# A change to a kernel

A Trainium2 kernel in raw Bass. Each change is traced through the code before it is run; then its result is given, and at the end why.

## The inputs

From the reference program:

~~~python
kernel_name = 'mk_seq_postln_d2_jaxref_r8_4bdee6'
~~~

The reference program's inputs, by name, type and shape:

~~~text
L0_attn_x: float32 [8, 256, 256]
L0_attn_Wq: float32 [16, 128, 256]
L0_attn_Wk: float32 [16, 128, 256]
L0_attn_Wv: float32 [16, 128, 256]
L0_ffn_router_w: float32 [256, 16]
L0_ffn_router_b: float32 [16]
L0_ffn_expert_w: float32 [256, 256]
L0_ffn_expert_b: float32 [256]
L1_attn_W: float32 [512, 256]
L1_attn_b: float32 [512]
L1_ffn_rms_weight: float32 [256]
L1_ffn_router_w: float32 [256, 8]
L1_ffn_w_gate: float32 [8, 256, 128]
L1_ffn_w_up: float32 [8, 256, 128]
L1_ffn_w_down: float32 [8, 128, 256]
L1_ffn_sw_gate: float32 [256, 128]
L1_ffn_sw_up: float32 [256, 128]
L1_ffn_sw_down: float32 [128, 256]
~~~

## The kernel

This version passes the check below. Parts that the changes do not touch are left out, as marked.

~~~python
from contextlib import ExitStack
import concourse.bass as bass
from concourse import mybir
F32 = mybir.dt.float32
BF16 = mybir.dt.bfloat16
I32 = mybir.dt.int32
F32R = mybir.dt.float32r
ACT = mybir.ActivationFunctionType
ALU = mybir.AluOpType
AX = mybir.AxisListType
P = 128
NB, T, C = 8, 256, 256
TT = T // P
NT = NB * TT
HC = 128
NH, HD = 16, 8
PAIRS = NH // 2
SLOTS = 6
KS = SLOTS * HD
KM = KS + 3
# ... lines 21 to 28 left out
VB = 4
LAG = 3
VW = 32
NEG = -1.0e30
SCALE = float(HD) ** -0.5
# ... lines 34 to 41 left out
QT = NT // Q
QN = QT * P
# ... lines 44 to 47 left out
def program(nc, x_in, Wq, Wk, Wv, r0_w, r0_b, e0_w, e0_b, W1, b1, rms_w, r1_w, w_gate, w_up, w_down,
            sw_gate, sw_up, sw_down, out):
    with ExitStack() as whole:
# ... lines 51 to 53 left out
        m.x = keep("x", [P, NT, C])
        m.xT = keep("xT", [P, 2, NB * T])
# ... lines 56 to 58 left out
        m.same = keep("same", [P, NB, E0], BF16)
        m.before = keep("before", [P, NB, E0], BF16)
        m.ones = keep("ones", [P, P])
        m.e0w = keep("e0w", [P, 2, C])
        m.e0b = keep("e0b", [P, C])
        m.w1_nat = keep("w1_nat", [P, 4, C])
# ... lines 65 to 73 left out
def attention(nc, m, x_in, Wq, Wk, Wv, r0_w, r0_b, e0_w, e0_b, W1, b1, rms_w, r1_w, w_gate, w_up, w_down,
              sw_gate, sw_up, sw_down):
    with ExitStack() as ctx:
        x, xT, sg, ident, half_neg = m.x, m.xT, m.sg, m.ident, m.half_neg
        def sb(name, shape, dt=F32):
            return ctx.enter_context(nc.sbuf_tensor(name, shape, dt))
        def psum(name, shape, dt=F32):
            return ctx.enter_context(nc.psum_tensor(name, shape, dt))
        def sem(name):
            return ctx.enter_context(nc.semaphore(name))
        def at_least(eng, s, n):
            if n > 0:
                eng.wait_ge(s, n)
# ... lines 87 to 91 left out
        stacks = sb("stacks", [P, 2, 2, TT, NH, 64], BF16)
# ... lines 93 to 95 left out
        qT = sb("qT", [P, 2, 2, PAIRS, T], BF16)
        vaug = sb("vaug", [P, VB, TT, NH, VW])
# ... lines 98 to 104 left out
        attn = sb("attn", [P, TT, 2, PAIRS, HD])
# ... lines 106 to 114 left out
        abank = [psum(f"abank{i}", [P, 512]) for i in range(2)]
        bbank = [psum(f"bbank{i}", [P, 512]) for i in range(3)]
        obank = psum("obank", [P, 512])
        ld_w = sem("ld_w")
        ld_x = [sem(f"ld_x{b}") for b in range(NB)]
        consts = sem("consts")
        wT_ps, wT_sb = sem("wT_ps"), sem("wT_sb")
        inT_ps, inT_sb = sem("inT_ps"), sem("inT_sb")
        qkv_ps, part_a, part_r, part_b, parts = sem("qkv_ps"), sem("part_a"), sem("part_r"), sem("part_b"), sem("parts")
        fill_ps, k_sb, q_sb = sem("fill_ps"), sem("k_sb"), sem("q_sb")
        a_ps, a_max = sem("a_ps"), sem("a_max")
        nm_tok, nmT_ps, nmT_sb, nm_rows = sem("nm_tok"), sem("nmT_ps"), sem("nmT_sb"), sem("nm_rows")
        b_ps, b_exp, b_cut, pv_ps, o_sb = sem("b_ps"), sem("b_exp"), sem("b_cut"), sem("pv_ps"), sem("o_sb")
        ot_ps = sem("ot_ps")
        ln_mv, ln_rs, ln_x = sem("ln_mv"), sem("ln_rs"), sem("ln_x")
# ... lines 130 to 135 stand in the diff
            return [0 <= s + ahead[n] < NB for n in range(MISC)]
        NMT, QKV0, QKV1, FILL2, FILL3, XT, LG, OT0, OT1, FILL0, FILL1, INT = range(MISC)
        ahead = {NMT: -1, QKV0: 1, QKV1: 1, FILL2: 0, FILL3: 0, XT: -3, LG: -3, OT0: -2, OT1: -2, FILL0: 1,
                 FILL1: 1, INT: 2}
        fills = [FILL0, FILL1, FILL2, FILL3]
        emptied = {NMT: (nmT_sb, 1, 1), OT0: (o_div, 2, 1), OT1: (o_div, 2, 2), INT: (inT_sb, 1, 1),
                   QKV0: (part_r, 2, 1), QKV1: (part_r, 2, 2), XT: (xT_sb, 1, 1),
                   LG: (lg_in, 1, 1), FILL0: (q_sb, 8, 2), FILL1: (q_sb, 8, 4),
                   FILL2: (q_sb, 8, 6), FILL3: (q_sb, 8, 8)}
        def chunk(k):
            u, c = divmod(k, 6)
            js = range(4) if c < 2 else (range(0, 2) if c < 4 else range(2, 4))
            return u, c, c % 2, [4 * u + j for j in js]
        def fill_view(b, f):
            return misc[fills[f] % 2][:, :].bitcast(BF16).rearrange("p (a r t) -> p a r t", a=2, r=2)
        block = ctx.enter_context(nc.Block())
        @block.sync
        def _(sp):
            sp.dma_start(x[:, 0:TT, :], x_in[0].rearrange("(n p) c -> p n c", p=P)).then_inc(ld_x[0], 16)
            for i, w in enumerate((Wq, Wk, Wv)):
                sp.dma_start(w_nat[:, i, :], w[:, 0:HD, 0:HC]).then_inc(ld_w, 16)
# ... lines 157 to 171 left out
            for dst, src in later:
                sp.dma_start(dst, src, allow_slow_non_contiguous=True).then_inc(ld_later, 16)
            for b in range(NB):
                sp.wait_ge(nmT_sb, b + 1)
                for par in range(2):
                    sp.dma_start(qT[64 * par + KS:64 * par + KM, b % 2, par, :, :],
                                 nmT[24 * par:24 * par + 24, :]
                                 ).then_inc(nm_rows, 16)
            sp.wait_ge(ld_later, 16 * len(later))
        N_LDW = 16 * (3 + 2)
        @block.gpsimd
        def _(pool):
            pool.memset(ident[:, :], 0.0).then_inc(pool_c, 1)
            pool.memset(ident_b[:, :], 0.0).then_inc(pool_c, 1)
            pool.memset(causal[:, :, :], 0.0).then_inc(pool_c, 1)
            pool.memset(half_neg[:, :], -0.5).then_inc(pool_c, 1)
            pool.wait_ge(pool_c, 4)
            for one in (ident, ident_b):
                pool.affine_select(out=one[:, :], in_=one[:, :], compare_op=ALU.not_equal, fill=1.0, base=0,
# ... lines 191 to 196 stand in the diff
                pool.wait_ge(masks, c + 1)
                pool.affine_select(out=m.same[:, 0, :], in_=m.same[:, 0, :], compare_op=ALU.not_equal, fill=1.0,
                                   base=-E0 * c, pattern=[[-1, E0]], channel_multiplier=1).then_inc(masks, 1)
            pool.wait_ge(masks, NB + 1)
            pool.tensor_copy(m.same[:, 1:, :], m.same[:, 0:1, :].to_broadcast([P, NB - 1, E0])).then_inc(masks, 1)
            pool.wait_ge(masks, NB + 2)
            pool.affine_select(out=m.before[:, :, :], in_=m.same[:, :, :], compare_op=ALU.is_gt, fill=0.0, base=0,
                               pattern=[[E0, NB], [0, E0]], channel_multiplier=-1).then_inc(masks, 1)
            def cut(b, u, lo, hi):
                pool.wait_ge(b_exp, 12 * b + 6 * u + hi)
                w = P if lo == 0 else T
                part = probs[:, u, lo:hi, :].rearrange("p c (h t) -> p (c h) t", t=w)[:, :, 0:P]
                pool.affine_select(out=part, in_=part, compare_op=ALU.is_ge, fill=0.0, base=0,
                                   pattern=[[0, 8], [1, P]], channel_multiplier=-1).then_inc(b_cut, 1)
            def add_attn(b):
                for t in range(TT):
                    pool.wait_ge(o_div, TT * b + t + 1)
                    xv = x[:, TT * b + t, 0:HC].rearrange("p (r a d) -> p a r d", a=2, d=HD)
                    pool.tensor_tensor(xv, xv, attn[:, t, :, :, :], ALU.add).then_inc(added, 1)
            def scales(b):
                pool.wait_ge(ln_mv, b + 1)
                at_least(pool, ln_x, TT * b)
# ... lines 219 to 232 left out
                    cut(s - 1, 1, 0, 2)
        N_CONST = 3
        @block.scalar
        def _(act):
            act.wait_ge(wT_ps, 1)
            act.copy(wT[:, :], misc[0][:, 0:3 * P]).then_inc(wT_sb, 1)
            def nmT_out(b):
                act.wait_ge(nmT_ps, b + 1)
                at_least(act, nm_rows, 32 * b)
                act.copy(nmT[:, :], misc[NMT % 2][:, :].bitcast(BF16)[0:48, 0:T]).then_inc(nmT_sb, 1)
            def inT_out(b):
                act.wait_ge(inT_ps, b + 1)
                act.copy(in_T[:, b % 2, :], misc[INT % 2][:, 0:T]).then_inc(inT_sb, 1)
            def qkv_out(b, t):
# ... lines 247 to 253 stand in the diff
                         bank[:, 2 * P:3 * P].rearrange("p (h d) -> p h d", d=HD)).then_inc(act_c, 1)
                if b >= 2 and t == 0:
                    act.wait_ge(fill_ps, 4 * (b - 1))
                act.copy(stacks[:, b % 2, :, t, :, 0:HD],
                         bank[:, 0:2 * P].rearrange("p (a h d) -> p a h d", a=2, d=HD)).then_inc(part_a, 1)
            def exps(b, k):
                n = 12 * b + k
                u = k // 6
                act.wait_ge(b_ps, n + 1)
                if k % 6 == 0:
                    at_least(act, pv_ps, 2 * b + u - 1)
                act.activation(probs[:, u, k % 6, :], bbank[n % 3][:, :], ACT.Exp, scale=SCALE).then_inc(b_exp, 1)
            def o_out(b, u):
                act.wait_ge(pv_ps, 2 * b + u + 1)
                if u == 0:
                    at_least(act, ot_ps, TT * (b - 1))
                act.copy(oT[:, b % 2, u, :, :], obank[:, :].rearrange("p (a t) -> p a t", a=2)).then_inc(o_sb, 1)
            def xT_out(b):
                act.wait_ge(xT_ps, b + 1)
                act.copy(xT[:, :, b * T:(b + 1) * T],
                         misc[XT % 2][:, :].rearrange("p (k t) -> p k t", k=2)).then_inc(xT_sb, 1)
            def fill_out(b, f):
# ... lines 276 to 278 left out
                act.copy(kT[:, b % 2, 2 * f:2 * f + 2, :], fill_view(b, f)[:, 1]).then_inc(k_sb, 1)
# ... lines 280 to 288 left out
            for s in range(-2, NB + 3):
                def has(n):
                    return uses(s)[n]
                for k in range(12):
# ... lines 293 to 297 left out
                    elif k in (1, 2) and has(QKV0):
                        qkv_out(s + 1, k - 1)
                    elif k in (3, 4) and has(FILL2):
                        fill_out(s, k - 1)
                    elif k == 5 and has(XT):
                        xT_out(s - 3)
                    elif k in FILL_SLOTS and has(FILL0):
                        fill_out(s + 1, FILL_SLOTS.index(k))
                    elif k == 11 and has(INT):
                        inT_out(s + 2)
                    b, kb = (s - 2, k + 12 - LAG) if k < LAG else (s - 1, k - LAG)
                    if 0 <= b < NB:
                        exps(b, kb)
                    if k == V1_SLOTS[1] and has(OT0):
                        o_out(s - 2, 1)
                    if k == 11 and has(NMT):
                        o_out(s - 1, 0)
                    if k == 8 and has(LG):
                        lg_out(s - 3)
        @block.vector
        def _(dve):
            ticks = [0]
            def tick(ins):
# ... lines 321 to 333 stand in the diff
                n = 12 * b + k
                u, c, par, pairs = chunk(k)
                t = 0 if c < 2 else 1
                dve.wait_ge(a_ps, n + 1)
                if k == 0:
                    at_least(dve, nm_tok, b)
                dve.tensor_reduce(mx[:, t, par, pairs[0]:pairs[-1] + 1],
                                  abank[n % 2][:, :].rearrange("p (h s) -> p h s", h=len(pairs)), AX.X,
                                  ALU.max).then_inc(a_max, 1)
            def neg_max(b):
                dve.wait_ge(a_max, 12 * (b + 1))
                at_least(dve, nmT_ps, b)
                v = tick(dve.tensor_scalar(nm[:, :, :, 0, :], mx[:, :, :, :], -1.0, None, ALU.mult))
                for i in range(2):
                    dve.wait_ge(dve_c, v)
                    src = mx if i == 0 else nmr
                    v = tick(dve.scalar_tensor_tensor(
                        nmr[:, :, :, :].rearrange("p t a r -> p (t a) r"),
                        src[:, :, :, :].rearrange("p t a r -> p (t a) r"), -1.0 if i == 0 else 1.0,
                        nm[:, :, :, i, :].rearrange("p t a r -> p (t a) r"), ALU.mult, ALU.subtract))
# ... lines 354 to 359 left out
            def qk_rest(b, t):
                dve.wait_ge(part_a, TT * b + t + 1)
                at_least(dve, parts, TT * (b - 1) + t + 1)
                dve.tensor_tensor(rest[:, t, :].rearrange("p (a h d) -> p a h d", a=2, d=HD),
                                  misc[(QKV0 + t) % 2][:, 0:2 * P].rearrange("p (a h d) -> p a h d", a=2, d=HD),
                                  stacks[:, b % 2, :, t, :, 0:HD], ALU.subtract).then_inc(part_r, 1)
            def qk_parts(b, t):
                stack = stacks[:, b % 2]
                q, k = stack[:, 0, t, :, :], stack[:, 1, t, :, :]
                first = stack[:, :, t, :, 0:HD]
                dve.wait_ge(part_r, TT * b + t + 1)
                dve.tensor_copy(rest_b[:, t, :], rest[:, t, :]).then_inc(part_b, 1)
                dve.tensor_copy(q[:, :, HD:3 * HD].rearrange("p h (i d) -> p h i d", i=2),
                                     first[:, 0].unsqueeze(2).to_broadcast([P, NH, 2, HD]))
                dve.tensor_copy(k[:, :, 3 * HD:4 * HD], first[:, 1])
                dve.tensor_copy(k[:, :, 5 * HD:6 * HD], first[:, 1])
                dve.wait_ge(part_b, TT * b + t + 1)
                sec = rest_b[:, t, :].rearrange("p (a h d) -> p a h d", a=2, d=HD)
                rst = rest[:, t, :].rearrange("p (a h d) -> p a h d", a=2, d=HD)
                dve.tensor_copy(stack[:, :, t, :, 4 * HD:5 * HD], sec)
                dve.tensor_copy(q[:, :, 3 * HD:4 * HD], sec[:, 0])
                dve.tensor_copy(k[:, :, HD:2 * HD], sec[:, 1])
                dve.tensor_tensor(q[:, :, 5 * HD:6 * HD], rst[:, 0], sec[:, 0], ALU.subtract)
                dve.tensor_tensor(k[:, :, 2 * HD:3 * HD], rst[:, 1], sec[:, 1], ALU.subtract).then_inc(parts, 1)
            def fill_out(b, f):
# ... lines 385 to 387 left out
                for par in range(2):
                    rows = slice(64 * par, 64 * par + 64)
                    dve.wait_ge(k_sb, 4 * b + f + 1)
                    dve.tensor_copy(qT[rows, b % 2, par, 2 * f:2 * f + 2, :], fill_view(b, f)[rows, 0]
                                    ).then_inc(q_sb, 1)
            def residual(b, t):
# ... lines 394 to 396 left out
                at_least(dve, o_div, tile)
                v = tick(dve.reciprocal(rden[:, :], o[:, :, HD]))
                dve.wait_ge(dve_c, v)
                at_least(dve, added, tile - 1)
                dve.tensor_tensor(attn[:, t, :, :, :].rearrange("p a r d -> p (a r) d"), o[:, :, 0:HD],
                                  rden[:, :].unsqueeze(2).to_broadcast([P, NH, HD]), ALU.mult
                                  ).then_inc(o_div, 1)
            def statistics(b):
# ... lines 405 to 407 left out
                at_least(dve, ln_x, TT * b)
# ... lines 409 to 414 left out
            def softmax_a(b):
                dve.wait_ge(lg_ps, b + 1)
                at_least(dve, lg_exp, b)
# ... lines 418 to 423 left out
                dve.tensor_tensor(lg[:, :, :], lg[:, :, :], lgm[:, :].unsqueeze(2).to_broadcast([P, TT, E0]),
                                  ALU.subtract).then_inc(lg_sub, 1)
# ... lines 426 to 453 left out
                        residual(s - 2, RES_SLOTS.index(k))
                    if k == 9 and has(LG):
                        softmax_b(s - 3)
                    if k == STAT_SLOT and has(OT0):
                        statistics(s - 2)
        @block.tensor
        def _(pe):
            pe.wait_ge(consts, N_CONST)
            pe.wait_ge(ld_w, N_LDW)
            for i in range(3):
                mm = pe.transpose(misc[0][:, i * P:(i + 1) * P], w_nat[:, i, :], ident[:, :])
            mm.then_inc(wT_ps, 1)
            pe.wait_ge(wT_sb, 1)
            def scores_a(b, k):
# ... lines 468 to 473 stand in the diff
                at_least(pe, a_max, n - 1)
                w = P if c < 2 else T
                t = 0 if c < 2 else 1
                pe.matmul(bank[:, :].rearrange("p (h s) -> p h s", h=len(pairs))[:, :, w - P:w], ident_b[:, :],
                          causal[:, 0:len(pairs), :], start=True, stop=False, skip_group_check=True)
                for j, pair in enumerate(pairs):
                    mm = pe.matmul(bank[:, j * w:(j + 1) * w], qT[:, b % 2, par, pair, t * P:(t + 1) * P],
                                   kT[:, b % 2, pair, 0:w], start=False, stop=True, skip_group_check=True)
                mm.then_inc(a_ps, 1)
            def scores_b(b, k):
                n = 12 * b + k
                u, c, par, pairs = chunk(k)
                bank = bbank[n % 3]
                if k == 0:
                    pe.wait_ge(nm_rows, 32 * (b + 1))
                at_least(pe, b_exp, n - 2)
                w, t0, s0 = (P, P, P) if c < 2 else (T, 0, 0)
                for j, pair in enumerate(pairs):
                    mm = pe.matmul(bank[:, j * w:(j + 1) * w], kT[:, b % 2, pair, s0:s0 + P],
                                   qT[:, b % 2, par, pair, t0:T], start=True, stop=True)
                mm.then_inc(b_ps, 1)
            def values(b, u, par):
                if par == 0:
                    pe.wait_ge(b_cut, 4 * b + 2 * u + 2)
                    at_least(pe, o_sb, 2 * b + u)
                if True:
                    for j in range(4):
                        h = 8 * u + 2 * j + par
                        pe.matmul(obank[32 * j:32 * j + 32, par * T:(par + 1) * T], vaug[:, b % VB, 0, h, :],
                                  probs[:, u, 2 + 2 * (j // 2) + par, (j % 2) * T:(j % 2 + 1) * T],
                                  start=True, stop=False)
                    for j in range(4):
                        h = 8 * u + 2 * j + par
                        mm = pe.matmul(obank[32 * j:32 * j + 32, par * T + P:(par + 1) * T], vaug[:, b % VB, 1, h, :],
                                       probs[:, u, par, j * P:(j + 1) * P], start=False, stop=True)
                if par == 1:
                    mm.then_inc(pv_ps, 1)
# ... lines 511 to 516 left out
            def nm_rows_T(b):
                free_bank(b - ahead[NMT], NMT)
                pe.wait_ge(nm_tok, b + 1)
                for t in range(TT):
                    mm = pe.transpose(misc[NMT % 2][:, :].bitcast(BF16)[0:48, t * P:(t + 1) * P],
                                      nm[:, t, :, :, :].rearrange("p a i r -> p (a i r)"), ident_b[:, :])
                mm.then_inc(nmT_ps, 1)
            def o_T(b, t):
# ... lines 525 to 527 left out
                for par in range(2):
                    for u in range(2):
                        g = par * 2 + u
                        mm = pe.transpose(misc[(OT0 + t) % 2][:, g * P:(g + 1) * P],
                                          oT[:, b % 2, u, par, t * P:(t + 1) * P], ident[:, :])
                mm.then_inc(ot_ps, 1)
            def in_tr(b):
                free_bank(b - ahead[INT], INT)
                pe.wait_ge(ld_x[b], 16)
                for t in range(TT):
                    mm = pe.transpose(misc[INT % 2][:, t * P:(t + 1) * P], x[:, TT * b + t, 0:HC], ident[:, :])
                mm.then_inc(inT_ps, 1)
# ... lines 540 to 544 left out
            def fill(b, f):
# ... lines 546 to 548 left out
                for a in range(2):
                    for r in range(2):
                        for t in range(TT):
                            pair = 2 * f + r
                            mm = pe.transpose(view[:, a, r, t, :],
                                              stacks[:, b % 2, a, t, 2 * pair:2 * pair + 2, :].rearrange("p h d -> p (h d)"),
                                              ident_b[:, :])
                mm.then_inc(fill_ps, 1)
            def x_T(b):
                free_bank(b - ahead[XT], XT)
                pe.wait_ge(ln_x, TT * (b + 1))
                for k in range(2):
                    for t in range(TT):
                        mm = pe.transpose(misc[XT % 2][:, (k * TT + t) * P:(k * TT + t + 1) * P],
                                          x[:, TT * b + t, k * P:(k + 1) * P], ident[:, :])
                mm.then_inc(xT_ps, 1)
            def logits(b):
                free_bank(b - ahead[LG], LG)
                pe.wait_ge(xT_sb, b + 1)
                for t in range(TT):
                    for k in range(2):
                        mm = pe.matmul(misc[LG % 2][:, t * E0:(t + 1) * E0],
                                       xT[:, k, (TT * b + t) * P:(TT * b + t + 1) * P], r0w[:, k, :],
                                       start=(k == 0), stop=(k == 1))
                mm.then_inc(lg_ps, 1)
            for s in range(-2, NB + 3):
                def has(n):
                    return uses(s)[n]
                for k in range(12):
# ... lines 578 to 581 left out
                    elif k in (1, 2) and has(QKV0):
                        qkv(s + 1, k - 1)
                    elif k in (3, 4) and has(FILL2):
                        fill(s, k - 1)
                    elif k == 5 and has(XT):
                        x_T(s - 3)
                    elif k == 6 and has(LG):
# ... lines 589 to 602 left out
def rest_of_layers(nc, m, out):
    with ExitStack() as ctx:
        x, xT, sg, ident, half_neg = m.x, m.xT, m.sg, m.ident, m.half_neg
        def sb(name, shape, dt=F32):
            return ctx.enter_context(nc.sbuf_tensor(name, shape, dt))
        def psum(name, shape, dt=F32):
            return ctx.enter_context(nc.psum_tensor(name, shape, dt))
        def sem(name):
            return ctx.enter_context(nc.semaphore(name))
        def at_least(eng, s, n):
            if n > 0:
                eng.wait_ge(s, n)
        w_lo = sb("w_lo", [P, 3, E1 + 1, 2, FF])
        w_hi = sb("w_hi", [P, 3, E1 + 1, 2, FF])
        r1_hi = sb("r1_hi", [P, 2, E1])
        r1_lo = sb("r1_lo", [P, 2, E1])
        prob = sb("prob", [P, 2, P])
        over = sb("over", [P, 2, P])
        tie = sb("tie", [P, 2, P])
        nth = sb("nth", [P, 2, P])
        cand = sb("cand", [P, 1], I32)
        flip = sb("flip", [P, 1], I32)
        cnt = sb("cnt", [P, 3], BF16)
        lim = sb("lim", [P, 2])
# ... lines 627 to 633 stand in the diff
            gate = first.enter_context(nc.sbuf_tensor("gate", [P, Q, 2, QN], F32))
            val = first.enter_context(nc.sbuf_tensor("val", [P, Q, 2, QN], F32))
        hT_hi = sb("hT_hi", [P, Q, 2, QN])
        hT_lo = sb("hT_lo", [P, Q, 2, QN])
        bst = sb("bst2", [P, NT, 6])
        mv = sb("mv2", [P, NT, 2])
        rstd = sb("rstd2", [P, NT])
        shift = sb("shift2", [P, NT])
        sq = sb("sq", [P, C])
        ss = sb("ss", [P, NT])
        rr = sb("rr", [P, NT])
        xr = sb("xr", [P, QT, C])
        lg1 = sb("lg1", [P, QT, E1])
        red = sb("red", [P, QT])
        p1 = sb("p1", [P, QT, E1])
        top = sb("top", [P, QT, E1])
        w1 = sb("w1", [P, NT, E1])
        half = sb("half", [P, 2, QN])
        act_in = sb("act_in", [P, 2, QN])
        act_hi = sb("act_hi", [P, 2, QN])
        act_lo = sb("act_lo", [P, 2, QN])
        tr = [psum(f"tr{i}", [P, 512]) for i in range(2)]
        mm = [psum(f"mm{i}", [P, 512]) for i in range(4)]
        zb, gb, ub = mm[0:2], mm[2], mm[3]
        dn = [psum(f"dn{i}", [P, 512]) for i in range(2)]
        y0_ok = sem("y0_ok")
        pr_ps, pr_sb, w1_ps, w1_sb = sem("pr_ps"), sem("pr_sb"), sem("w1_ps"), sem("w1_sb")
        cand_ok, counted, totals = sem("cand_ok"), sem("counted"), sem("totals")
        y0_ps, y0_sb = sem("y0_ps"), sem("y0_sb")
        chosen, g_ps, g_sb = sem("chosen"), sem("g_ps"), sem("g_sb")
        ln_mv = [sem(f"ln{i}_mv") for i in range(3)]
        ln_rs = [sem(f"ln{i}_rs") for i in range(3)]
        rr_ok = sem("rr_ok")
        ln_dve = [sem(f"ln{i}_dve") for i in range(3)]
        ln_act = [sem(f"ln{i}_act") for i in range(3)]
        x2_ps, x2_sb = sem("x2_ps"), sem("x2_sb")
        z_ps, z_sb, g_ok, scanned, h_ps, h_add = (sem("z_ps"), sem("z_sb"), sem("g_ok"), sem("scanned"),
                                                  sem("h_ps"), sem("h_add"))
        sq_ok, ms_ok, xr_ok, xr_ps, hT_ok = sem("sq_ok"), sem("ms_ok"), sem("xr_ok"), sem("xr_ps"), sem("hT_ok")
        lg_ps, lg_rd, lg_sub, lg_exp, w_ok = sem("lg1_ps"), sem("lg1_rd"), sem("lg1_sub"), sem("lg1_exp"), sem("w_ok")
# ... lines 674 to 679 stand in the diff
        def row(weights, r):
            return weights[:, r % 3, r // 3].rearrange("p k f -> p (k f)")
        (ADD, NORM, TURN, LIN0, LIN1, SCAN, HID, NORM1, RMS, TURN1, ROUTE0, ROUTE1) = range(12)
        STAGES = 12
        steps = []
        for t in range(FIRST_EXPERT + Q * EX + 2):
            stages = [(t - b, q) for q, b in enumerate(BEGIN) if 0 <= t - b < STAGES]
            steps.append((t - FIRST_EXPERT, stages))
        tr_uses = []
        for _, stages in steps:
# ... lines 690 to 696 stand in the diff
            if k == 0:
                return pe.wait_ge(g_sb, 1)
            before = tr_uses[:k] if i == 0 else [u for u in tr_uses[:k] if u[0] != ROUTE0]
            if not before:
                return pe.wait_ge(g_sb, 1)
            pg, pq = before[-1]
            if pg == ROUTE0:
                pe.wait_ge(lg_sub, pq + 1)
            else:
                pe.wait_ge(tr_read[pg], 2 * pq + i + 1)
        def follow(emit_stage, emit_expert):
            for i, stages in steps:
                if 0 <= i <= Q * EX + 1:
                    emit_expert(i, lambda: [emit_stage(g, q) for g, q in stages])
# ... lines 711 to 736 left out
        def _(pool):
            def add_bias(i):
                pool.wait_ge(y0_sb, i + 1)
                yv = y0[:, 2 * i:2 * i + 2, :]
                pool.tensor_tensor(yv, yv, m.e0b[:, :].unsqueeze(1).to_broadcast([P, 2, C]), ALU.add
                                   ).then_inc(y0_ok, 1)
            for r in range(BITS):
                if r < 3 * EX:
                    pool.wait_ge(whi_ok, r + 1)
                    pool.tensor_tensor(row(w_lo, r).bitcast(F32R), row(m.w, r), row(w_hi, r), ALU.subtract
# ... lines 747 to 766 left out
            def stage(g, q):
                if g == ADD:
                    scales(0, q)
                elif g in (LIN0, LIN1):
                    sigmoid(q, g - LIN0)
                elif g == HID:
                    scales(1, q)
                elif g == RMS:
                    over_rms(q)
            def expert(i, side):
                if i < Q * EX:
                    pool.wait_ge(hi_ok, i + 1)
                    at_least(pool, dn_ps, 2 * (i - 1))
                    for h in range(2):
                        at = slice(h * QN // 2, (h + 1) * QN // 2)
                        pool.tensor_tensor(act_lo[:, i % 2, at].bitcast(F32R), act_in[:, i % 2, at], act_hi[:, i % 2, at],
                                           ALU.subtract).then_inc(lo_ok, 1)
                if i > 0 and i % EX == 0:
                    scales(2, i // EX - 1)
                side()
            follow(stage, expert)
        @block.scalar
# ... lines 789 to 795 stand in the diff
                act.copy(y0[:, 2 * i:2 * i + 2, :], mm[i % 4][:, :].rearrange("p (n c) -> p n c", n=2)
                         ).then_inc(y0_sb, 1)
            act.wait_ge(act_c, 1)
# ... lines 799 to 805 stand in the diff
                               scale=0.5).then_inc(z_sb, 1)
                act.wait_ge(z_ps, 4 * q + 2 * k + 2)
                act.activation(val[:, q, k, :], zb[1][:, :], ACT.Tanh,
                               bias=m.b1[:, 2 + k:3 + k]).then_inc(z_sb, 1)
            def squares(q):
                normed(act, 1, q)
                for n in range(QT * q, QT * (q + 1)):
                    at_least(act, sq_ok, n)
                    act.activation(sq[:, :], x[:, n, :], ACT.Square, accum_out=ss[:, n:n + 1]).then_inc(sq_ok, 1)
            def hT_out(q):
                for k in range(2):
                    act.wait_ge(xr_ps, 2 * q + k + 1)
                    act.activation(hT_hi[:, q, k, :].bitcast(F32R), tr[k][:, :], ACT.Copy,
                                   scale=m.rms[:, k:k + 1]).then_inc(hT_ok, 1)
            def lg_out(q):
                act.wait_ge(lg_sub, q + 1)
                act.activation(p1[:, :, :], lg1[:, :, :], ACT.Exp).then_inc(lg_exp, 1)
            def stage(g, q):
                if g == NORM:
                    normalise(act, 0, q, range(ON_DVE, QT))
                elif g == TURN:
                    x2_out(q)
                elif g in (LIN0, LIN1):
                    squash(q, g - LIN0)
                elif g == NORM1:
                    normalise(act, 1, q, range(ON_DVE, QT))
                    squares(q)
                elif g == TURN1:
                    hT_out(q)
                elif g == ROUTE0:
                    lg_out(q)
            def expert(i, side):
                if 0 < i <= Q * EX:
                    j = i - 1
                    act.wait_ge(act_ok, j + 1)
                    at_least(act, dn_ps, 2 * (j - 1))
                    act.copy(act_hi[:, j % 2, :].bitcast(F32R), act_in[:, j % 2, :]).then_inc(hi_ok, 1)
                if i < Q * EX:
                    act.wait_ge(gu_ps, 2 * i + 1)
                    at_least(act, act_ok, i - 1)
                    act.activation(half[:, i % 2, :], gb[:, :], ACT.Tanh, scale=0.5).then_inc(sil_ok, 1)
                if i > 1 and i % EX == 1:
                    normalise(act, 2, i // EX - 1, range(ON_DVE, QT))
                side()
            follow(stage, expert)
        @block.vector
        def _(dve):
            ticks = [0]
            def tick(ins):
                ticks[0] += 1
                ins.then_inc(dve_c, 1)
                return ticks[0]
# ... lines 858 to 863 stand in the diff
                dve.wait_ge(cand_ok, r + 1)
                at_least(dve, totals, r)
                dve.tensor_scalar(over[:, :, :].rearrange("p j t -> p (j t)"),
                                  prob[:, :, :].rearrange("p j t -> p (j t)"), cand[:, :].bitcast(F32), None,
                                  ALU.is_ge, ALU.add, accum_out=cnt[:, 0:1]).then_inc(counted, 1)
                if r < 3 * (E1 + 1):
                    dve.tensor_copy(row(w_hi, r).bitcast(F32R), row(m.w, r)).then_inc(whi_ok, 1)
                elif r == 3 * (E1 + 1):
                    dve.tensor_copy(r1_hi[:, :, :].bitcast(F32R), m.r1w[:, :, :]).then_inc(r1_ok, 1)
                elif r == 3 * (E1 + 1) + 1:
                    dve.wait_ge(r1_ok, 1)
                    dve.tensor_tensor(r1_lo[:, :, :].bitcast(F32R), m.r1w[:, :, :], r1_hi[:, :, :], ALU.subtract
                                      ).then_inc(r1_ok, 1)
                dve.wait_ge(totals, r + 1)
                v = tick(dve.tensor_scalar(flip[:, :], tr[1][:, r % 2:r % 2 + 1], float(TOP), float(bit), ALU.is_lt,
# ... lines 879 to 894 left out
            v = tick(dve.tensor_copy(tot[:, :], tr[1][:, 2:7]))
# ... lines 896 to 898 left out
            v = tick(dve.tensor_tensor(lim[:, 1:2], lim[:, 0:1], tot[:, 1:2], ALU.subtract))
            dve.wait_ge(dve_c, v)
            v = tick(dve.tensor_tensor(lim[:, :], lim[:, :], tot[:, 3:5], ALU.subtract))
# ... lines 902 to 910 left out
            dve.tensor_reduce(gsum[:, :].rearrange("p (j c) -> p j c", j=2),
                              tr[0][:, 0:2 * P].rearrange("p (j c e) -> p j c e", j=2, e=E0), AX.X, ALU.add
# ... lines 913 to 931 left out
            def recur(q):
                for k in range(2):
                    dve.wait_ge(g_ok, 2 * q + k + 1)
                    dve.wait_ge(z_sb, 4 * q + 2 * k + 2)
                    for h in range(2):
                        at = slice(T * h, T * (h + 1))
                        w = dve.tensor_tensor_scan(hid[:, q, k, at], gate[:, q, k, at], val[:, q, k, at], 0.0,
                                                   ALU.mult, ALU.add)
                    w.then_inc(scanned, 1)
            def add_hidden(q):
                for i in range(2):
                    dve.wait_ge(h_ps, 2 * q + i + 1)
                    xv = x[:, QT * q + 2 * i:QT * q + 2 * i + 2, :]
                    dve.tensor_tensor(xv, xv, tr[i][:, :].rearrange("p (n c) -> p n c", n=2), ALU.add
                                      ).then_inc(h_add, 1)
                dve.wait_ge(h_add, 2 * (q + 1))
                statistics(1, q)
            def mean_square(q):
                n0, n1 = QT * q, QT * (q + 1)
                dve.wait_ge(sq_ok, n1)
                dve.tensor_scalar(ss[:, n0:n1], ss[:, n0:n1], 1.0 / C, RMS_EPS, ALU.mult, ALU.add).then_inc(ms_ok, 1)
            def over_rms(q):
                dve.wait_ge(rr_ok, q + 1)
                at_least(dve, xr_ps, 2 * q)
# ... lines 956 to 958 left out
                for k in range(2):
                    dve.wait_ge(hT_ok, 2 * q + k + 1)
                    dve.scalar_tensor_tensor(hT_lo[:, q, k, :].bitcast(F32R), tr[k][:, :], m.rms[:, k:k + 1],
                                             hT_hi[:, q, k, :], ALU.mult, ALU.subtract).then_inc(hlo_ok, 1)
            wide = [P, QT, E1]
            def route_in(q):
                dve.wait_ge(lg_ps, q + 1)
                at_least(dve, w_ok, q)
                z = tr[0][:, 0:QT * E1].rearrange("p (n e) -> p n e", e=E1)
                v = tick(dve.tensor_reduce(red[:, :], z, AX.X, ALU.max))
                dve.wait_ge(dve_c, v)
                dve.tensor_tensor(lg1[:, :, :], z, red[:, :].unsqueeze(2).to_broadcast(wide), ALU.subtract
                                  ).then_inc(lg_sub, 1)
            def route_out(q):
# ... lines 973 to 984 left out
                v = tick(dve.memset(top[:, :, TOP1:], -1.0))
                dve.wait_ge(dve_c, v)
                v = tick(dve.reciprocal(red[:, :], red[:, :]))
                wv = w1[:, QT * q:QT * (q + 1), :]
                for n in range(QT):
                    v = tick(dve.match_replace(out=w1[:, QT * q + n, :], in_to_replace=top[:, n, :],
                                               in_values=p1[:, n, :], imm_value=0.0))
                dve.wait_ge(dve_c, v)
                v = tick(dve.tensor_tensor(wv, p1[:, :, :], wv, ALU.subtract))
                dve.wait_ge(dve_c, v)
                dve.scalar_tensor_tensor(wv, wv, 0.5, red[:, :].unsqueeze(2).to_broadcast(wide), ALU.mult, ALU.mult
                                         ).then_inc(w_ok, 1)
            def stage(g, q):
                if g == ADD:
# ... lines 999 to 1004 stand in the diff
                    add_hidden(q)
                elif g == NORM1:
                    normalise(dve, 1, q, range(ON_DVE))
                elif g == RMS:
                    mean_square(q)
                elif g == TURN1:
                    over_rms(q)
                elif g == ROUTE0:
                    route_in(q)
                elif g == ROUTE1:
                    route_out(q)
            def gated(i):
                h = half[:, i % 2, :]
                dve.wait_ge(sil_ok, i + 1)
# ... lines 1019 to 1021 left out
                at_least(dve, lo_ok, 2 * (i - 1))
                dve.tensor_tensor(act_in[:, i % 2, :], h, ub[:, :], ALU.mult
                                  ).then_inc(act_ok, 1)
            def add_down(i):
# ... lines 1026 to 1028 left out
                for t in range(QT):
# ... lines 1030 to 1034 left out
                    d = dn[t // 2][:, (t % 2) * C:(t % 2 + 1) * C]
# ... lines 1036 to 1046 left out
                    dve.wait_ge(dn_add, QT * i)
                    statistics(2, i // EX - 1)
                side()
            follow(stage, expert)
        @block.tensor
        def _(pe):
            for j in range(2):
                w = pe.transpose(tr[0][:, j * P:(j + 1) * P],
                                 sg[:, NB * j:NB * (j + 1), :].rearrange("p c e -> p (c e)"), ident[:, :])
            w.then_inc(pr_ps, 1)
            for k in range(2):
                for d in range(4):
                    w = pe.transpose(mm[k][:, d * P:(d + 1) * P], m.w1_nat[:, d, k * P:(k + 1) * P], ident[:, :])
                w.then_inc(w1_ps, 1)
            def y0_piece(k):
# ... lines 1062 to 1068 stand in the diff
                if part == 1 and n % 2 == 1:
                    w.then_inc(y0_ps, 1)
            same = m.same[:, :, :].rearrange("p c e -> p (c e)")
            before = m.before[:, :, :].rearrange("p c e -> p (c e)")
            for r in range(BITS):
                pe.wait_ge(counted, r + 1)
                at_least(pe, cand_ok, r)
                pe.matmul(tr[1][:, r % 2:r % 2 + 1], same, cnt[:, 0:1], start=True, stop=True).then_inc(totals, 1)
                for k in range(2 * NT * r // BITS, 2 * NT * (r + 1) // BITS):
                    y0_piece(k)
            pe.wait_ge(counted, BITS + 1)
            pe.matmul(tr[1][:, 2:5], same, cnt[:, :], start=True, stop=True)
            pe.matmul(tr[1][:, 5:7], before, cnt[:, 1:3], start=True, stop=True).then_inc(totals, 1)
            pe.wait_ge(chosen, 1)
            for j in range(2):
                w = pe.transpose(tr[0][:, j * P:(j + 1) * P], over[:, j, :], ident[:, :])
            w.then_inc(g_ps, 1)
            pe.wait_ge(y0_sb, NT // 2)
            def x2_T(q):
                normed(pe, 0, q)
                for k in range(2):
                    tr_free(pe, TURN, q, k)
                    for t in range(QT):
# ... lines 1092 to 1106 stand in the diff
                for i in range(2):
                    tr_free(pe, HID, q, i)
                    for t in range(2):
                        for k in range(2):
                            n = 2 * i + t
                            w = pe.transpose(tr[i][:, (2 * t + k) * P:(2 * t + k + 1) * P],
                                             hid[:, q, k, n * P:(n + 1) * P], ident[:, :])
                    w.then_inc(h_ps, 1)
            def h_T(q):
                pe.wait_ge(xr_ok, QT * (q + 1))
                for k in range(2):
                    tr_free(pe, TURN1, q, k)
# ... lines 1119 to 1129 stand in the diff
                tr_free(pe, ROUTE0, q, 0)
                for t in range(QT):
                    for k in range(2):
                        at = slice(t * P, (t + 1) * P)
                        w = three_passes(tr[0][:, t * E1:(t + 1) * E1], (hT_hi[:, q, k, at], hT_lo[:, q, k, at]),
                                         (r1_hi[:, k, :], r1_lo[:, k, :]), k == 0, k == 1)
                w.then_inc(lg_ps, 1)
            def stage(g, q):
                if g == TURN:
                    x2_T(q)
                elif g in (LIN0, LIN1):
                    linear(q, g - LIN0)
                elif g == HID:
                    hidden_T(q)
                elif g == TURN1:
                    h_T(q)
                elif g == ROUTE0:
                    logits(q)
            def gate_up(i):
                q, e = divmod(i, EX)
                if e == 0:
                    pe.wait_ge(hlo_ok, 2 * (q + 1))
                if q == 0:
                    pe.wait_ge(wlo_ok, 3 * (e + 1))
                for j, (bank, free) in enumerate(((gb, mul_ok), (ub, act_ok))):
                    at_least(pe, free, i)
                    for k in range(2):
                        w = three_passes(bank[:, :], (w_hi[:, j, e, k, :], w_lo[:, j, e, k, :]),
                                         (hT_hi[:, q, k, :], hT_lo[:, q, k, :]), k == 0, k == 1)
                    w.then_inc(gu_ps, 1)
            def down(i):
                e = i % EX
                pe.wait_ge(hi_ok, i + 1)
                for t in range(QT):
                    if t % 2 == 0:
                        pe.wait_ge(lo_ok, 2 * i + t // 2 + 1)
                        at_least(pe, dn_add, QT * (i - 1) + t + 2)
                    at = slice(t * P, (t + 1) * P)
                    w = three_passes(dn[t // 2][:, (t % 2) * C:(t % 2 + 1) * C],
                                     (act_hi[:, i % 2, at], act_lo[:, i % 2, at]),
# ... lines 1170 to 1183 left out
def kernel(**inputs):
# ... lines 1185 to 1193 left out
    out = nc.dram_tensor("out", (NB, T, C), F32, kind="ExternalOutput").ap()
    program(nc, *args, out)
    return run_bass_kernel_spmd(nc, [arrays], core_ids=[0]).results[0]["out"]
~~~

## The check

Each version is built for the chip and then run in the instruction-level simulator with its race detector on. The run must end, and the outputs must be finite and agree with the reference within bounds. A version can fail by a data race, a semaphore race, a deadlock, NaN or inf, wrong values, a read of memory that it has not written, or a refusal by the build. The simulator fills memory that was never written with NaN and refuses most reads of bytes that still belong to an earlier tile.

## Change 1, to the kernel above

~~~diff
--- before.py
+++ after.py
@@ -130,6 +130,7 @@
         xT_ps, xT_sb = sem("xT_ps"), sem("xT_sb")
         lg_ps, lg_in, lg_sub, lg_exp, s_tok = sem("lg_ps"), sem("lg_in"), sem("lg_sub"), sem("lg_exp"), sem("s_tok")
         o_div, added, filled = sem("o_div"), sem("added"), sem("filled")
+        v_fixed, q_zero = sem("v_fixed"), sem("q_zero")
         dve_c, act_c, pool_c = sem("dve_c"), sem("act_c"), sem("pool_c")
         ld_later, masks = sem("ld_later"), sem("masks")
         def uses(s):
@@ -191,6 +192,15 @@
                                    pattern=[[-1, P]], channel_multiplier=1).then_inc(consts, 1)
             pool.affine_select(out=causal[:, :, :], in_=causal[:, :, :], compare_op=ALU.is_ge, fill=NEG, base=0,
                                pattern=[[0, 4], [-1, P]], channel_multiplier=1).then_inc(consts, 1)
+            beside = vaug[:, :, :, :, HD:].rearrange("p b t h d -> p (b t h) d")
+            pool.memset(beside, 0.0).then_inc(v_fixed, 1)
+            pool.wait_ge(v_fixed, 1)
+            pool.memset(beside[:, :, 0:1], 1.0).then_inc(v_fixed, 1)
+            for par in range(2):
+                other = slice(64 - 64 * par, P - 64 * par)
+                pool.wait_ge(*((v_fixed, 2) if par == 0 else (q_zero, 1)))
+                pool.memset(qT[other, :, par, :, :].bitcast(F32), 0.0).then_inc(q_zero, 1)
+            pool.wait_ge(q_zero, 2)
             pool.memset(m.ones[:, :], 1.0).then_inc(pool_c, 1)
             pool.memset(m.same[:, 0, :], 0.0).then_inc(masks, 1)
             for c in range(NB):
@@ -247,7 +257,8 @@
                 act.wait_ge(qkv_ps, TT * b + t + 1)
                 bank = misc[(QKV0 + t) % 2]
                 if b == 0 and t == 0:
-                    act.wait_ge(filled, 7)
+                    act.wait_ge(v_fixed, 2)
+                    act.wait_ge(filled, 3)
                 if b >= VB and t == 0:
                     act.wait_ge(pv_ps, 2 * (b - VB + 1))
                 act.copy(vaug[:, b % VB, t, :, 0:HD],
@@ -321,13 +332,9 @@
                 ticks[0] += 1
                 ins.then_inc(dve_c, 1)
                 return ticks[0]
-            dve.memset(vaug[:, :, :, :, :].rearrange("p a t h d -> p (a t h) d"), 0.0).then_inc(filled, 1)
-            for par in range(2):
-                other = slice(64 - 64 * par, P - 64 * par)
-                dve.memset(qT[other, :, par, :, :].bitcast(F32), 0.0).then_inc(filled, 1)
-            dve.memset(stacks[:, :, :, :, :, :].rearrange("p b a t h d -> p (b a t h) d"), 0.0).then_inc(filled, 1)
-            dve.wait_ge(filled, 4)
-            dve.memset(vaug[:, :, :, :, HD:HD + 1].rearrange("p a t h d -> p (a t h) d"), 1.0).then_inc(filled, 1)
+            below = stacks[:, :, :, :, :, KS:].rearrange("p b a t h d -> p (b a t h) d")
+            dve.memset(below, 0.0).then_inc(filled, 1)
+            dve.wait_ge(filled, 1)
             for i in range(2):
                 dve.memset(stacks[:, i, 1, :, :, KS:KM].rearrange("p t h d -> p (t h) d"), 1.0).then_inc(filled, 1)
             def maxima(b, k):
@@ -468,6 +475,8 @@
                 n = 12 * b + k
                 u, c, par, pairs = chunk(k)
                 bank = abank[n % 2]
+                if n == 0:
+                    pe.wait_ge(q_zero, 2)
                 if c == 0:
                     pe.wait_ge(k_sb, 4 * b + 2 * u + 2)
                     pe.wait_ge(q_sb, 8 * b + 4 * u + 4)
@@ -627,7 +636,10 @@
         tot = sb("tot", [P, 5])
         gsum = sb("gsum", [P, NT])
         y0 = sb("y0", [P, NT, C])
-        w1T = sb("w1T", [P, 2, 2 * C])
+        w1T_hi = sb("w1T_hi", [P, 2, 2 * C])
+        w1T_lo = sb("w1T_lo", [P, 2, 2 * C])
+        x2_hi = sb("x2_hi", [P, 2, 2, QN])
+        x2_lo = sb("x2_lo", [P, 2, 2, QN])
         b1h = sb("b1h", [P, 2])
         hid = y0[:, :, :].rearrange("p (q n) c -> p q (n c)", q=Q).rearrange("p q (k t) -> p q k t", k=2)
         with ExitStack() as first:
@@ -674,6 +686,7 @@
         gu_ps, sil_ok, act_ok, dn_ps, dn_add = sem("gu_ps"), sem("sil_ok"), sem("act_ok"), sem("dn_ps"), sem("dn_add")
         dve_c, act_c, pool_c = sem("dve_c2"), sem("act_c2"), sem("pool_c2")
         stored = sem("stored")
+        x2_low, w1_low = sem("x2_low"), sem("w1_low")
         mul_ok, hi_ok, lo_ok = sem("mul_ok"), sem("hi_ok"), sem("lo_ok")
         whi_ok, wlo_ok, hlo_ok, r1_ok = sem("whi_ok"), sem("wlo_ok"), sem("hlo_ok"), sem("r1_ok")
         EX = E1 + 1
@@ -690,7 +703,7 @@
             for g, q in stages:
                 if g in (TURN, HID, TURN1, ROUTE0):
                     tr_uses.append((g, q))
-        tr_read = {TURN: x2_sb, HID: h_add, TURN1: hlo_ok}
+        tr_read = {TURN: x2_low, HID: h_add, TURN1: hlo_ok}
         block = ctx.enter_context(nc.Block())
         def tr_free(pe, g, q, i):
             k = tr_uses.index((g, q))
@@ -789,7 +802,7 @@
         def _(act):
             for k in range(2):
                 act.wait_ge(w1_ps, k + 1)
-                act.copy(w1T[:, k, :], mm[k][:, :]).then_inc(w1_sb, 1)
+                act.copy(w1T_hi[:, k, :].bitcast(F32R), mm[k][:, :]).then_inc(w1_sb, 1)
             act.mul(b1h[:, :], m.b1[:, 0:2], 0.5).then_inc(act_c, 1)
             for i in range(NT // 2):
                 act.wait_ge(y0_ps, i + 1)
@@ -799,7 +812,8 @@
             def x2_out(q):
                 for k in range(2):
                     act.wait_ge(x2_ps, 2 * q + k + 1)
-                    act.copy(xT[:, k, QN * q:QN * (q + 1)], tr[k][:, :]).then_inc(x2_sb, 1)
+                    at_least(act, z_ps, 4 * (q - 1))
+                    act.copy(x2_hi[:, q % 2, k, :].bitcast(F32R), tr[k][:, :]).then_inc(x2_sb, 1)
             def squash(q, k):
                 act.wait_ge(z_ps, 4 * q + 2 * k + 1)
                 act.activation(gate[:, q, k, :], zb[0][:, :], ACT.Tanh, bias=b1h[:, k:k + 1],
@@ -858,6 +872,10 @@
             dve.wait_ge(pr_ps, 1)
             dve.tensor_copy(prob[:, :, :], tr[0][:, 0:2 * P].rearrange("p (j t) -> p j t", j=2)).then_inc(pr_sb, 1)
             dve.memset(cand[:, :], 1 << (BITS - 1)).then_inc(cand_ok, 1)
+            for k in range(2):
+                dve.wait_ge(w1_sb, k + 1)
+                dve.tensor_tensor(w1T_lo[:, k, :].bitcast(F32R), mm[k][:, :], w1T_hi[:, k, :], ALU.subtract
+                                  ).then_inc(w1_low, 1)
             dve.wait_ge(pr_sb, 1)
             for r in range(BITS):
                 bit = 1 << (BITS - 1 - r)
@@ -999,6 +1017,12 @@
                     add_experts(q)
                 elif g == NORM:
                     normalise(dve, 0, q, range(ON_DVE))
+                elif g == TURN:
+                    for k in range(2):
+                        dve.wait_ge(x2_sb, 2 * q + k + 1)
+                        at_least(dve, z_ps, 4 * (q - 1))
+                        dve.tensor_tensor(x2_lo[:, q % 2, k, :].bitcast(F32R), tr[k][:, :], x2_hi[:, q % 2, k, :],
+                                          ALU.subtract).then_inc(x2_low, 1)
                 elif g == SCAN:
                     recur(q)
                 elif g == HID:
@@ -1062,7 +1086,7 @@
                 n, part = divmod(k, 2)
                 i = n // 2
                 if n % 2 == 0 and part == 0:
-                    pe.wait_ge(w1_sb, 2)
+                    pe.wait_ge(w1_low, 2)
                     at_least(pe, y0_sb, i - 3)
                 w = pe.matmul(mm[i % 4][:, (n % 2) * C:(n % 2 + 1) * C], xT[:, part, n * P:(n + 1) * P],
                               m.e0w[:, part, :], start=(part == 0), stop=(part == 1))
@@ -1092,15 +1116,21 @@
                         w = pe.transpose(tr[k][:, t * P:(t + 1) * P], x[:, QT * q + t, k * P:(k + 1) * P],
                                          ident[:, :])
                     w.then_inc(x2_ps, 1)
+            def three_passes(dst, a, b, first=True, last=True):
+                for n, (u, v) in enumerate(((0, 0), (0, 1), (1, 0))):
+                    w = pe.matmul(dst, a[u].bitcast(F32R), b[v].bitcast(F32R), start=first and n == 0,
+                                  stop=last and n == 2)
+                return w
             def linear(q, k):
                 for j in range(2):
                     d = 2 * j + k
                     at_least(pe, z_sb, 4 * q + 2 * k + j - 1)
                     for c in range(2):
                         if k == 0 and j == 0:
-                            pe.wait_ge(x2_sb, 2 * q + c + 1)
-                        w = pe.matmul(zb[j][:, :], w1T[:, c, d * P:(d + 1) * P], xT[:, c, QN * q:QN * (q + 1)],
-                                      start=(c == 0), stop=(c == 1))
+                            pe.wait_ge(x2_low, 2 * q + c + 1)
+                        at = slice(d * P, (d + 1) * P)
+                        w = three_passes(zb[j][:, :], (w1T_hi[:, c, at], w1T_lo[:, c, at]),
+                                         (x2_hi[:, q % 2, c, :], x2_lo[:, q % 2, c, :]), c == 0, c == 1)
                     w.then_inc(z_ps, 1)
             def hidden_T(q):
                 pe.wait_ge(scanned, 2 * (q + 1))
@@ -1119,11 +1149,6 @@
                     for t in range(QT):
                         w = pe.transpose(tr[k][:, t * P:(t + 1) * P], xr[:, t, k * P:(k + 1) * P], ident[:, :])
                     w.then_inc(xr_ps, 1)
-            def three_passes(dst, a, b, first=True, last=True):
-                for n, (u, v) in enumerate(((0, 0), (0, 1), (1, 0))):
-                    w = pe.matmul(dst, a[u].bitcast(F32R), b[v].bitcast(F32R), start=first and n == 0,
-                                  stop=last and n == 2)
-                return w
             def logits(q):
                 pe.wait_ge(hlo_ok, 2 * (q + 1))
                 pe.wait_ge(r1_ok, 2)
~~~

### Trace

1. Hunks in order:
   - New `v_fixed`, `q_zero`.
   - GpSimd fills `vaug[..., HD:]` and the opposite halves of `qT`.
   - ACT gate `filled, 7` becomes `v_fixed, 2` and `filled, 3`.
   - VectorE keeps only the `stacks[..., KS:]` fill and the ones.
   - PE waits `q_zero, 2` at `n == 0`.
   - `w1T` becomes `w1T_hi` and `w1T_lo`; `x2_hi`, `x2_lo` are new.
   - New `x2_low`, `w1_low`; `tr_read[TURN]` is now `x2_low`.
   - ACT writes `w1T_hi` and `x2_hi`.
   - VectorE writes `w1T_lo` and `x2_lo`.
   - `y0_piece` waits `w1_low`.
   - `linear` uses `three_passes`, which moves up; its old place goes.

2. `vaug`: is every column written before PE reads it? HD=8, VW=32. `beside` covers columns 8..31 over 4·2·16=128 rows; `v_fixed` goes 0→1, a wait for 1, then column 8 becomes 1.0 and `v_fixed` is 2. ACT writes 0:8 after `act.wait_ge(v_fixed, 2)`. `values` waits `b_cut`, which follows `b_exp`, which ACT raises after that wait. This closes, and the memset is SBUF only, so it is legal on GpSimd.

3. `qT`: par 0 zeroes partitions 64..127, par 1 zeroes 0..63. `fill_out` writes rows 64·par..64·par+63 of the same par, and the DMA writes 64·par+48..50. These are disjoint from the zeroed halves. `q_zero` reaches 1, is waited for, then reaches 2. The first full read is `scores_a(0, 0)`, behind `pe.wait_ge(q_zero, 2)`; `scores_b` follows on the same queue. Each count has a single reachable set of increments, so no semaphore race arises.

4. `stacks`: columns 0..47 are no longer zeroed; does any stay unwritten? KS=48. For q: 0:8 by ACT, 8:24 first, 24:32 sec, 32:40 sec, 40:48 the difference. For k: 0:8 ACT, 8:16 sec, 16:24 difference, 24:32 first, 32:40 sec, 40:48 first. All 48 columns are covered per tile. Columns 48..63 come from `below`, then two ones fills after `filled` 1. Total of `filled` is 1+2=3, matching ACT's new wait. The old 7 was 1+2+1+1+2. Closed.

5. `w1T_lo`: VectorE waits `w1_sb, k + 1`, then reads one PSUM operand, `mm[k]`, and SBUF `w1T_hi`. ACT's read of the bank ended by then. `y0_piece` rewrites `mm` only after `w1_low, 2`. VectorE stands on this before its first `counted`; PE has already issued both transposes before waiting `counted`, so no cycle forms.

6. `x2_hi` and `x2_lo`: q=0 and q=1 have no slot wait; q=2 waits `z_ps` 4, q=3 waits 8. Each quarter raises `z_ps` four times, so slot q%2 is free of quarter q-2. `x2_low` is raised after VectorE waited for `x2_sb, 2 * q + k + 1`, so ACT and VectorE reads of `tr[k]` are serial, and `tr_free` for the next user waits 2q+i+1 on `x2_low`. `linear` waits 2q+c+1 for each c. The order of TURN of q against LIN1 of q-2 depends on `BEGIN`, which is left out; with quarters begun in order at least one step apart, q-2 is emitted first in a shared step.

7. `three_passes` for `linear`: start only at c=0, n=0; stop only at c=1, n=2. The six matmuls accumulate into one 512-column bank. All four operands are written through `bitcast(F32R)`. The output is fp32 PSUM, M=128, N=512. The function is defined before `logits` uses it.

8. Does the space hold? The growth is `w1T` 4096 → 8192 bytes, plus `x2_hi` and `x2_lo` at 2·2·512·4=8192 each: 20480 bytes per partition. QT is 4 (two banks of two tiles), Q is 4, QN 512. A gate bank is 128×512, so FF=128. `match_replace` takes `top[:, n, :]`; an eight-wide entry gives E1=8, and `r == 3 * (E1 + 1) + 1` = 28 then falls within a 30-bit search. EX is 9.

9. Kept tensors, taking `m.w` as one of them (the lines that allocate it are left out), per partition in bytes: `x` 16384, `xT` 16384, `m.w` 3·9·2·128·4=27648, `w1_nat` 4096, `e0w` 2048, `e0b` 1024, `sg` 1024, `ident` 512, `ones` 512, `same` and `before` 512, routers and biases about 216. Sum about 70360.

10. Second phase: `w_lo` and `w_hi` 55296; `r1_hi`, `r1_lo` 128; `prob`, `over`, `tie`, `nth` 4096; small items about 114; `y0` 16384; `w1T_hi`, `w1T_lo` 8192; `x2_hi`, `x2_lo` 16384. `gate` and `val` (32768) sit in `first`, which closes before `hT_hi` and `hT_lo`, so those 32768 overlay them and count once. Then `bst2`, `mv2` and the like 640; `sq` 1024, `ss`, `rr` 128; `xr` 4096; `lg1`, `p1`, `top`, `red` 400; `w1` 512; `half`, `act_in`, `act_hi`, `act_lo` 16384. Sum about 156546.

11. With `m.w` so counted, together about 226900 bytes after the change, 206430 before. The Trainium skill's page on SBUF gives 224 KiB active and about 208 KiB usable, 212992 bytes, once the DMA-descriptor scratch is set aside. Before, on that count: about 6500 bytes free. After: about 13900 bytes over. Does an overlay save it? `hid` is already a view of `y0`, `xT` is still read by `y0_piece`, and the new tensors are allocated beside `y0`, outside `first`. The attention scope's own tensors are not in this sum. Nothing printed frees the 13900 bytes. So counted, the total would fit only if nearly the whole 229376 bytes were available; the lines that construct the builder object are left out.

12. Weighing. The synchronisation traces clean: the riskiest new accesses, VectorE's read of `tr[k]` and the reuse of `x2` slots, are closed by `x2_sb` and `z_ps`. The one fault found is space: the second phase outgrows the usable partition, which would be met at allocation, before anything runs. The remaining doubt is how much scratch the left-out construction reserves. The forecast is a build refusal for lack of SBUF.

Verdict before the run: the build refuses it (chance of passing: 35 in 100).

### Result

The version passed the check.

## Why change 1 passed

A near version failed with a data race:

~~~text
RaceCondition: Serialization hazard (Pool instruction with Q7 core 4 writing SBUF partitions 64-79 then Pool instruction with Q7 core 0 writing SBUF partitions 64-79): the earlier instruction is Pool instruction #13 and engine Pool is only synchronized with Pool instructions through #8 when the current instruction issues; two Q7 cores both reading, or both writing, the same 16 SBUF partitions at the same time can corrupt data and hang the Pool engine (seen on trn2 hardware). Make the Pool engine wait for the earlier instruction's completion before it issues the current one.
Earlier instruction:
[cut]
~~~

From that version to this one:

~~~diff
--- before.py
+++ after.py
@@ -195,9 +195,11 @@
             beside = vaug[:, :, :, :, HD:].rearrange("p b t h d -> p (b t h) d")
             pool.memset(beside, 0.0).then_inc(v_fixed, 1)
+            pool.wait_ge(v_fixed, 1)
+            pool.memset(beside[:, :, 0:1], 1.0).then_inc(v_fixed, 1)
             for par in range(2):
                 other = slice(64 - 64 * par, P - 64 * par)
+                pool.wait_ge(*((v_fixed, 2) if par == 0 else (q_zero, 1)))
                 pool.memset(qT[other, :, par, :, :].bitcast(F32), 0.0).then_inc(q_zero, 1)
-            pool.wait_ge(v_fixed, 1)
-            pool.memset(beside[:, :, 0:1], 1.0).then_inc(v_fixed, 1)
+            pool.wait_ge(q_zero, 2)
             pool.memset(m.ones[:, :], 1.0).then_inc(pool_c, 1)
             pool.memset(m.same[:, 0, :], 0.0).then_inc(masks, 1)
~~~

The place most easily broken is the new Pool run that mixes operands starting at partition 0 and at 64. Counted from the operand's start, core 4 of a full-height memset serves 64-79, while core 0 serves 64-79 in `qT[other, :, par, :, :]` at par 0 (`other` = 64..127).

The near version issued that fill with no wait after `pool.memset(beside, 0.0)`. The message says core 4 then core 0, both writing 64-79, with Pool synchronized only through #8; the pair is likely these two, since the message is cut.

Here `pool.wait_ge(*((v_fixed, 2) if par == 0 else (q_zero, 1)))` makes Pool wait for both `beside` fills first. The `q_zero, 1` and `q_zero, 2` waits complete the half-height fills before `m.ones`, a full-height memset, issues; the near version also had the reverse order, a full-height column fill after the par 0 fill.

Different addresses do not help: the message's rule is about two cores on the same 16 partitions. The Trainium skill's GPSIMD page adds that consecutive Pool instructions are no barrier between cores. In the kernel before the change, VectorE did these fills, so no Q7 cores met.

On a chip. No chip run of this version is shown, and a pass in the simulator leaves that open.

The trace in hindsight. Step 11 went wrong: "After: about 13900 bytes over." The sums recount to 226906 bytes, but they count `m.w` as kept: its `with nc.sbuf_tensor("w", ...)` closes after `attention`, before `rest_of_layers`, so `w_lo` takes its 27648 bytes and the second phase holds about 199200. The pass shows the build found room; with `m.w` released, the second phase fits in about 208 KiB with the scratch set aside. Step 12 repeated the error, forecasting a refusal for lack of SBUF, and its list of the riskiest new accesses left out the Pool fills.

Step 3 called the halves "disjoint" and counted `q_zero`, but asked only about bytes. It never asked which Q7 core serves which partitions, though `other = slice(64 - 64 * par, P - 64 * par)` starts at 64 on the first trip, right after full-height memsets. Step 2 likewise closed without that question. The deciding waits were thus read only as counts. Steps 4 to 7 stand.

To carry over. When fills move to Pool and their operands start at different partitions, map each one's cores from its start and look for a completion wait wherever two different cores touch the same 16 partitions. Before forecasting a space refusal, check which tensors are still held: one whose `with` has closed leaves its bytes to the next allocation.
